# A change to a kernel

A Trainium2 kernel in Tile for eight cores. Each change is traced through the code before it is run; then its result is given, and at the end why.

## The inputs

From the reference program:

~~~python
kernel_name = 'mk_early_fusion_d1_tok_img512_r4_9b5503'
~~~

The reference program's inputs, by name, type and shape, before any split over the cores:

~~~text
x: bfloat16 [16, 3, 224, 224]
txt: bfloat16 [16, 128, 128]
L0_tok_W_main: bfloat16 [64, 768]
L0_tok_b_main: bfloat16 [64]
L0_tok_W_sx: bfloat16 [16, 768]
L0_tok_b_sx: bfloat16 [16]
L0_tok_W_sy: bfloat16 [16, 768]
L0_tok_b_sy: bfloat16 [16]
L0_tok_ln_g: bfloat16 [128]
L0_tok_ln_b: bfloat16 [128]
L0_attn_Wq: bfloat16 [128, 128]
L0_attn_Wk: bfloat16 [128, 128]
L0_attn_Wv: bfloat16 [128, 128]
L0_attn_gn_weight: bfloat16 [128]
L0_attn_gn_bias: bfloat16 [128]
L0_ffn_gate_w: bfloat16 [8, 128]
L0_ffn_w1: bfloat16 [8, 512, 128]
L0_ffn_w2: bfloat16 [8, 128, 512]
L0_ffn_w3: bfloat16 [8, 512, 128]
L0_ffn_sw1: bfloat16 [512, 128]
L0_ffn_sw2: bfloat16 [128, 512]
~~~

## The kernel

This version passes the check below. Lines that stand in the diff are not repeated here, as marked.

~~~python
import numpy as np
import concourse.bass as bass
import concourse.tile as tile
from concourse import mybir
from concourse.libnrt import (
    PhysicalAddress,
    get_dma_mask_from_physical,
    logical_to_physical_core_id,
)
DT = mybir.dt
F32, F32R, BF16, FP16 = DT.float32, DT.float32r, DT.bfloat16, DT.float16
ACTF = mybir.ActivationFunctionType
ALU = mybir.AluOpType
AX = mybir.AxisListType
EPS = 1e-5
S = 324
NI = 196
CK = [(0, 98), (98, 98), (196, 128)]
CAP = 192
HC = 96
NSLOT = 8 * CAP
GROUP = [list(range(8))]
_ALL8 = ("core_a", "core_b", "hbm")
def input_shard_spec():
    return {
        "x": (_ALL8, None, None, None),
        "txt": (_ALL8, None, None),
        "L0_ffn_w1": (_ALL8, None, None),
        "L0_ffn_w2": (_ALL8, None, None),
        "L0_ffn_w3": (_ALL8, None, None),
    }
def _tables():
    D = 128
    sv = (np.arange(0, D, 2, dtype=np.float64) + 0.4 * D) / (1.4 * D)
    sc = sv[None] ** (np.arange(S)[:, None] / 512.0)
    fr = 1.0 / 10000.0 ** (np.arange(64) / 64.0)
    ang = np.arange(S)[:, None] * fr[None]
    sin = np.repeat(np.sin(ang) * sc, 2, -1)
    cos = np.repeat(np.cos(ang) * sc, 2, -1)
    sin[:, 0::2] *= -1.0
    dec = np.broadcast_to(0.9 ** np.arange(S)[None, :], (128, S))
    p = np.arange(128)
    gavg = (p[:, None] // 16 == p[None, :] // 16) / 16.0
    ident = np.eye(128)
    vdec = np.stack([0.9 ** -(float(s0) + p) for s0, _ in CK], 1)
# ... lines 46 to 69 stand in the diff
    with ExitStack() as st:
        P = st.enter_context(tc.tile_pool(name="p", bufs=1))
        W2 = st.enter_context(tc.tile_pool(name="w2", bufs=2))
        R = st.enter_context(tc.tile_pool(name="r", bufs=6, space=bass.MemoryType.PSUM))
        FP = st.enter_context(tc.tile_pool(name="fp", bufs=1, space=bass.MemoryType.PSUM))
        est = ExitStack()
# ... lines 76 to 264 stand in the diff
            last = q == 15
            for b in range(2):
                pr = slice(64 * b, 64 * b + 48)
                if q < 8:
                    nc.tensor.matmul(tko(b, 64, 96, 0, 14, 0, 13), XS[pr, q, :], win(b, 0, 14, 1, 14, q), start=False, stop=False, skip_group_check=True)
                else:
# ... lines 271 to 399 stand in the diff
        mx = small("mx", [128, 6])
        nc.vector.tensor_reduce(mx[:], lgv, AX.X, ALU.max)
        oh = small("oh", [128, 6, 8])
# ... lines 403 to 409 stand in the diff
        ohb = small("ohb", [128, 6, 8], BF16)
        nc.vector.tensor_tensor(ohb[:], pri[:].unsqueeze(1).to_broadcast([128, 6, 8]), mx[:].unsqueeze(2).to_broadcast([128, 6, 8]), ALU.is_equal)
        rk = bank()
        nc.tensor.matmul(rk[:, 0:48], LSTR, ohb[:].rearrange("p j e -> p (j e)"), start=True, stop=False)
        for j in range(5):
            nc.tensor.matmul(
                rk[:, 8 * (j + 1) : 48].rearrange("p (j e) -> p j e", e=8),
                onesb[:],
                ohb[:, j : j + 1, :].to_broadcast([128, 5 - j, 8]),
                start=False,
                stop=(j == 4),
            )
        rkv = rk[:, 0:48].rearrange("p (j e) -> p j e", e=8)
        ok = small("ok", [128, 6, 8])
# ... lines 424 to 430 stand in the diff
        slot = small("slot", [128, 6])
        nc.vector.tensor_reduce(slot[:], sl[:], AX.X, ALU.add)
        nc.vector.tensor_scalar(slot[:], slot[:], -1.0, None, ALU.add)
        xs = L.tile([128, NSLOT], BF16, name="xs")
        PM = [L.tile([128, NSLOT], FP16, name=f"PM{j}") for j in range(6)]
        x2h = P.tile([128, 6, 128], FP16, name="x2h")
        nc.gpsimd.tensor_copy(x2h[:], x2r[:])
        for j in range(6):
            nc.vector.tensor_scalar(PM[j][:], iota[:], slot[:, j : j + 1], None, ALU.is_equal)
        for m in range(3):
            gp = bank()
            for j in range(6):
                nc.tensor.matmul(gp[:], x2r[:, j, :], PM[j][:, 512 * m : 512 * m + 512], start=(j == 0), stop=(j == 5))
            nc.scalar.copy(xs[:, 512 * m : 512 * m + 512], gp[:])
        slb = P.tile([128, 6, 128], FP16, name="slb")
        nc.vector.tensor_copy(slb[:], slot[:].unsqueeze(2).to_broadcast([128, 6, 128]))
        srow = P.tile([96, 2, S], FP16, name="srow")
        for b in range(2):
            rp = bank()
            for ci, (s0, n) in enumerate(CK):
                nc.tensor.matmul(rp[0:96, s0 : s0 + n], slb[0:n, 3 * b + ci, 0:96], id16[0:n, 0:n], start=True, stop=True)
            nc.scalar.copy(srow[:, b, :], rp[0:96, 0:S])
        PT = L.tile([96, 16, 2 * S], FP16, name="PT")
        gt = L.tile([128, 4, 2 * S], BF16, name="gt")
        for c in range(4):
            for b in range(2):
# ... lines 457 to 469 stand in the diff
            for hf in range(2):
                p1, p3 = bank(), bank()
                for i in range(2):
                    c = 2 * hf + i
                    nc.tensor.matmul(p1[:, CAP * i : CAP * i + CAP], WE[:, e, 128 * c : 128 * c + 128], xe, start=True, stop=True)
                for i in range(2):
                    c = 2 * hf + i
                    nc.tensor.matmul(p3[:, CAP * i : CAP * i + CAP], WE[:, e, 512 + 128 * c : 512 + 128 * c + 128], xe, start=True, stop=True)
                sg = W2.tile([128, 2 * CAP], BF16, name="sg", tag="sg")
                nc.scalar.activation(sg[:], p1[:, 0 : 2 * CAP], ACTF.Silu)
                nc.vector.tensor_tensor(hT[:, 2 * hf : 2 * hf + 2, :].rearrange("p a s -> p (a s)"), p3[:, 0 : 2 * CAP], sg[:], ALU.mult)
            yp = bank()
            for hf in range(2):
                for c in range(4):
                    nc.tensor.matmul(yp[0:96, 128 * hf : 128 * hf + 128], hT[:, c, HC * hf : HC * hf + HC], WE[:, e, 1024 + 128 * c : 1024 + 128 * c + 128], start=(c == 0), stop=(c == 3))
# ... lines 485 to 496 stand in the diff
        with tc.collective(replica_groups=GROUP, shared_outs=[recv[:]], sems=2) as cc:
            for arm in tc.SwitchCoreId([mybir.EngineType.Pool]):
                r = arm.logical % 8
                base_l = arm.logical - r
                phys = [logical_to_physical_core_id(base_l + i, arm.node_id_4, trn_type="TRN2") for i in range(8)]
                pa = PhysicalAddress.from_phys(phys[0], node_id=arm.node_id_4)
                if r:
                    m = get_dma_mask_from_physical(arm.pa.phys, phys[0])
                    for b in range(2):
                        cc.remote_dma(recv[:, r, b, :], fin[b][:].rearrange("p j d -> p (j d)"), remote_sem=cc.sems[b], pid=pa.pnc, routing_id=pa.rid, dma_engine_mask=m)
                else:
                    cc.wait_entry_barrier(synchronizes=[recv[:]])
                    tot = sum(bin(get_dma_mask_from_physical(phys[i], phys[0])).count("1") for i in range(1, 8))
                    for b in range(2):
                        cc.wait_inc(cc.sems[b], tot, acquire=[recv[:, :, b, :]])
        for b in range(2):
            nc.sync.dma_start(ov[:, 1:8, b, :], recv[:, 1:8, b, :])
~~~

## The check

Each version is built for the chip and then run in the instruction-level simulator with its race detector on. The run must end, and the outputs must be finite and agree with the reference within bounds. A version can fail by a data race, a semaphore race, a deadlock, NaN or inf, wrong values, a read of memory that it has not written, or a refusal by the build. The simulator fills memory that was never written with NaN and refuses most reads of bytes that still belong to an earlier tile. Tile gives a tile its slot at its first write; tiles of one tag take their slots in the order in which the code first writes them, while other ready work may be reordered; a deadlock over slots is found when the kernel is built.

## Change 1, to the kernel above

~~~diff
--- before.py
+++ after.py
@@ -46,24 +46,25 @@
     phi = ((p % 64 < 48) & (p % 16 >= 8)).astype(float)[:, None]
     plo = ((p % 64 < 48) & (p % 16 < 8)).astype(float)[:, None]
     even = ((p // 16) % 2 == 0).astype(float)[:, None]
-    prow = np.stack([p + 96.0 * k for k in range(16)], 1)
+    prow = np.stack([p + float(HC) * k for k in range(16)], 1)
     valid = np.stack([(p < CK[j % 3][1]).astype(float) for j in range(6)], 1)
-    a = np.concatenate(
-        [cos.T, sin.T, dec, gavg, ident, vdec, phi, plo, even, 1 - even, prow, valid], 1
-    ).astype(np.float32)
+    a1 = np.concatenate([phi, plo, even, 1 - even, prow, valid, vdec, ident - 1.0 / 128, ident - gavg, gavg, ident], 1).astype(np.float32)
+    a2 = np.concatenate([cos.T, sin.T, dec], 1).astype(np.float32)
     cmask = (p[:, None] <= p[None, :]).astype(float)
     bdiag = (p[:, None] // 16 == p[None, :] // 16).astype(float)
     lstrict = (p[:, None] < p[None, :]).astype(float)
-    b = np.concatenate([ident, cmask, bdiag, lstrict], 1).astype(np.float32)
+    b = np.concatenate([cmask, bdiag, lstrict], 1).astype(np.float32)
     iota = np.broadcast_to(np.arange(NSLOT)[None, :], (128, NSLOT)).astype(np.float16)
-    return a, b, iota, np.eye(128).astype(np.float16)
+    return a1, a2, b, iota, np.eye(128).astype(np.float16)
 def kernel(tc, ins, outs):
     import ml_dtypes
     nc = tc.nc
     out = outs[0]
-    ta, tb, tiota, tid16 = _tables()
-    d_a = nc.inline_tensor(ta, name="tab_a")
+    ta1, ta2, tb, tiota, tid16 = _tables()
+    d_a1 = nc.inline_tensor(ta1, name="tab_a1")
+    d_a2 = nc.inline_tensor(ta2, name="tab_a2")
     d_b = nc.inline_tensor(tb.astype(ml_dtypes.bfloat16), name="tab_b")
+    d_idb = nc.inline_tensor(np.eye(128).astype(ml_dtypes.bfloat16), name="tab_idb")
     d_iota = nc.inline_tensor(tiota, name="tab_iota")
     d_id16 = nc.inline_tensor(tid16, name="tab_id16")
     from contextlib import ExitStack
@@ -76,189 +77,277 @@
         E = est.enter_context(tc.tile_pool(name="e", bufs=1))
         def bank(dtype=F32, n=512):
             return R.tile([128, n], dtype, name="bk", tag="bk")
+        nc.scalar.preload_act_table_set("natural_log_exp_and_others")
         X = E.tile([128, 14, 224], BF16, name="X")
-        for c in range(3):
-            for b in range(2):
-                eng = nc.sync if b == 0 else nc.scalar
-                eng.dma_start(X[64 * b + 16 * c : 64 * b + 16 * c + 16, :, :], ins["x"][b, c].rearrange("(n p) w -> p n w", p=16))
         WN = E.tile([96, 4, 16, 16], BF16, name="WN")
-        nc.gpsimd.memset(WN[:, 3, :, :], 0.0)
+        IDB_ = P.tile([128, 128], BF16, name="IDB")
+        IDB = IDB_[:]
+        A1 = P.tile([128, ta1.shape[1]], F32, name="A1")
+        A2 = P.tile([128, 3, S], F32, name="A2")
+        B_ = P.tile([128, 384], BF16, name="B_")
+        txt = P.tile([128, 2, 128], BF16, name="txt")
+        nc.vector.memset(WN[:, 3, :, :], 0.0)
+        def loadx(eng, b, c):
+            eng.dma_start(X[64 * b + 16 * c : 64 * b + 16 * c + 16, :, :], ins["x"][b, c].rearrange("(n p) w -> p n w", p=16))
+        nc.sync.dma_start(IDB_[:], d_idb[:, :])
         nc.scalar.dma_start(WN[0:64, 0:3], ins["L0_tok_W_main"][:, :].rearrange("o (c p q) -> o c p q", c=3, p=16))
         nc.scalar.dma_start(WN[64:80, 0:3], ins["L0_tok_W_sx"][:, :].rearrange("o (c p q) -> o c p q", c=3, p=16))
         wsy = ins["L0_tok_W_sy"][:, :].rearrange("o (c p q) -> o c p q", c=3, p=16)
         for k in range(2):
             nc.scalar.dma_start(WN[80:96, 0:3, 8 * k : 8 * k + 8], wsy[:, :, 8 - 8 * k : 16 - 8 * k])
-        A_ = P.tile([128, ta.shape[1]], F32, name="A_")
-        B_ = P.tile([128, 512], BF16, name="B_")
-        nc.gpsimd.dma_start(B_[:], d_b[:, :])
-        txt = P.tile([128, 2, 128], BF16, name="txt")
+        nc.sync.dma_start(A1[:], d_a1[:, :])
+        for c in range(3):
+            loadx(nc.sync, 0, c)
         nc.gpsimd.dma_start(txt[:], ins["txt"][:, :, :].rearrange("b t d -> t b d"))
+        for c in range(3):
+            loadx(nc.gpsimd if c else nc.scalar, 1, c)
+        nc.sync.dma_start(A2[:], d_a2[:, :].rearrange("p (a s) -> p a s", a=3))
+        rows5 = E.tile([5, 128], BF16, name="rows5")
+        for name, row, lo, hi in [
+            ("L0_tok_b_main", 0, 0, 64),
+            ("L0_tok_b_sx", 0, 64, 80),
+            ("L0_tok_b_sx", 0, 80, 96),
+            ("L0_tok_b_sy", 0, 96, 112),
+            ("L0_tok_b_sy", 0, 112, 128),
+            ("L0_tok_ln_g", 1, 0, 128),
+            ("L0_tok_ln_b", 2, 0, 128),
+            ("L0_attn_gn_weight", 3, 0, 128),
+            ("L0_attn_gn_bias", 4, 0, 128),
+        ]:
+            nc.sync.dma_start(rows5[row : row + 1, lo:hi], ins[name][:].rearrange("(o p) -> o p", o=1))
+        qkv = P.tile([128, 3, 128], BF16, name="qkv")
+        for i, nm in ((1, "L0_attn_Wk"), (0, "L0_attn_Wq"), (2, "L0_attn_Wv")):
+            nc.gpsimd.dma_start(qkv[:, i, :], ins[nm][:, :])
+        nc.sync.dma_start(B_[:], d_b[:, :])
         w1n = E.tile([128, 4, 128], BF16, name="w1n")
         w3n = E.tile([128, 4, 128], BF16, name="w3n")
         w2n = E.tile([128, 512], BF16, name="w2n")
-        nc.sync.dma_start(w1n[:], ins["L0_ffn_w1"][0].rearrange("(c p) d -> p c d", p=128))
-        nc.sync.dma_start(w3n[:], ins["L0_ffn_w3"][0].rearrange("(c p) d -> p c d", p=128))
-        nc.sync.dma_start(w2n[:], ins["L0_ffn_w2"][0])
-        bias = P.tile([128, 8], BF16, name="bias")
-        sm = {"L0_tok_b_main": (0, 0), "L0_tok_ln_g": (0, 1), "L0_tok_ln_b": (0, 2), "L0_attn_gn_weight": (0, 3), "L0_attn_gn_bias": (0, 4)}
-        cols = [
-            ("L0_tok_b_main", 0, 64, 0),
-            ("L0_tok_b_sx", 64, 80, 0),
-            ("L0_tok_b_sx", 80, 96, 0),
-            ("L0_tok_b_sy", 96, 112, 0),
-            ("L0_tok_b_sy", 112, 128, 0),
-            ("L0_tok_ln_g", 0, 128, 1),
-            ("L0_tok_ln_b", 0, 128, 2),
-            ("L0_attn_gn_weight", 0, 128, 3),
-            ("L0_attn_gn_bias", 0, 128, 4),
-        ]
-        for name, lo, hi, c in cols:
-            nc.gpsimd.dma_start(bias[lo:hi, c : c + 1], ins[name][:].rearrange("(p o) -> p o", o=1))
-        nc.sync.dma_start(A_[:], d_a[:, :])
-        qkv = P.tile([128, 3, 128], BF16, name="qkv")
-        for i, nm in enumerate(["L0_attn_Wq", "L0_attn_Wk", "L0_attn_Wv"]):
-            nc.scalar.dma_start(qkv[:, i, :], ins[nm][:, :])
+        nc.gpsimd.dma_start(w1n[:], ins["L0_ffn_w1"][0].rearrange("(c p) d -> p c d", p=128))
+        nc.gpsimd.dma_start(w3n[:], ins["L0_ffn_w3"][0].rearrange("(c p) d -> p c d", p=128))
+        nc.gpsimd.dma_start(w2n[:], ins["L0_ffn_w2"][0])
         gw = P.tile([8, 128], BF16, name="gw")
-        nc.scalar.dma_start(gw[:], ins["L0_ffn_gate_w"][:, :])
+        nc.sync.dma_start(gw[:], ins["L0_ffn_gate_w"][:, :])
         s1n = E.tile([128, 4, 128], BF16, name="s1n")
         s2n = E.tile([128, 512], BF16, name="s2n")
-        nc.gpsimd.dma_start(s1n[:], ins["L0_ffn_sw1"][:, :].rearrange("(c p) d -> p c d", p=128))
-        nc.gpsimd.dma_start(s2n[:], ins["L0_ffn_sw2"][:, :])
+        nc.sync.dma_start(s1n[:], ins["L0_ffn_sw1"][:, :].rearrange("(c p) d -> p c d", p=128))
+        nc.sync.dma_start(s2n[:], ins["L0_ffn_sw2"][:, :])
         iota = P.tile([128, NSLOT], FP16, name="iota")
         nc.sync.dma_start(iota[:], d_iota[:, :])
         id16 = P.tile([128, 128], FP16, name="id16")
         nc.sync.dma_start(id16[:], d_id16[:, :])
-        o = 0
-        COS = A_[:, 0:S]
-        SIN = A_[:, S : 2 * S]
-        DEC = A_[:, 2 * S : 3 * S]
-        o = 3 * S
-        GAVG = A_[:, o : o + 128]
-        ID32 = A_[:, o + 128 : o + 256]
-        o += 256
-        VDEC = A_[:, o : o + 3]
-        PHI = A_[:, o + 3 : o + 4]
-        PLO = A_[:, o + 4 : o + 5]
-        EVEN = A_[:, o + 5 : o + 6]
-        ODD = A_[:, o + 6 : o + 7]
-        PROW = A_[:, o + 7 : o + 23]
-        VALID = A_[:, o + 23 : o + 29]
-        IDB = B_[:, 0:128]
-        CMASK = B_[:, 128:256]
-        BDIAG = B_[:, 256:384]
-        LSTR = B_[:, 384:512]
+        PHI, PLO, EVEN, ODD = (A1[:, i : i + 1] for i in range(4))
+        PROW = A1[:, 4:20]
+        VALID = A1[:, 20:26]
+        VDEC = A1[:, 26:29]
+        CEN, CGR, GAVG, ID32 = (A1[:, 29 + 128 * i : 29 + 128 * i + 128] for i in range(4))
+        CMASK, BDIAG, LSTR = (B_[:, 128 * i : 128 * i + 128] for i in range(3))
         onesr = P.tile([128, 128], F32R, name="onesr")
         ones32 = P.tile([128, 128], F32, name="ones32")
         nc.vector.memset(ones32[:], 1.0 / 128.0)
         nc.vector.tensor_copy(onesr[:], ones32[:])
-        gavr = P.tile([128, 128], F32R, name="gavr")
         onesb = P.tile([128, 128], BF16, name="onesb")
         nc.vector.memset(onesb[:], 1.0)
         epsc = P.tile([128, 1], F32, name="epsc")
         nc.vector.memset(epsc[:], EPS)
-        recv = P.tile([108, 8, 2, 384], BF16, name="recv")
-        nc.gpsimd.memset(recv[:].rearrange("p a b c -> p (a b c)").bitcast(F32), 0.0)
-        WQ = E.tile([96, 16, 2, 64], BF16, name="WQ")
-        wsrc = WN[:].rearrange("o c p q -> o q (c p)")
-        nc.vector.tensor_copy(WQ[:, :, 0, :], wsrc)
-        nc.gpsimd.tensor_copy(WQ[0:96, :, 1, :], wsrc)
         U = E.tile([128, 16, 128], BF16, name="U")
         XS = E.tile([128, 16, 32], BF16, name="XS")
         YS = E.tile([128, 32, 32], BF16, name="YS")
-        nc.gpsimd.memset(U[:, :, 64:96], 0.0)
-        nc.gpsimd.memset(XS[:], 0.0)
-        nc.gpsimd.memset(YS[:], 0.0)
-        for k in range(4):
-            tp = bank()
-            tv = tp[:].rearrange("p (q o) -> p q o", q=4)
-            for i in range(4):
-                nc.tensor.matmul(tv[:, i, 0:96], WQ[:, 4 * k + i, :, :].rearrange("o a b -> o (a b)"), B_[0:96, 0:96], start=True, stop=True)
-            nc.scalar.copy(U[:, 4 * k : 4 * k + 4, 0:64], tv[:, :, 0:64])
-            sx, sy = tv[:, :, 64:80], tv[:, :, 80:96]
-            q0 = 4 * k
-            if k < 2:
-                nc.vector.tensor_copy(U[:, 8 + q0 : 12 + q0, 64:80], sx)
-                nc.vector.tensor_copy(XS[:, 8 + q0 : 12 + q0, 16:32], sx)
-            else:
-                nc.vector.tensor_copy(U[:, q0 - 8 : q0 - 4, 80:96], sx)
-                nc.vector.tensor_copy(XS[:, q0 - 8 : q0 - 4, 0:16], sx)
-            nc.vector.tensor_scalar(U[:, q0 : q0 + 4, 96:112], sy, PHI, None, ALU.mult)
-            nc.vector.tensor_scalar(U[:, q0 : q0 + 4, 112:128], sy, PLO, None, ALU.mult)
-            nc.scalar.activation(YS[:, q0 : q0 + 4, 0:16], sy, ACTF.Copy, scale=PLO)
-            nc.scalar.activation(YS[:, 16 + q0 : 20 + q0, 16:32], sy, ACTF.Copy, scale=PHI)
-        wmine = E.tile([128, 1536], BF16, name="wmine")
-        for g, wsb in enumerate([w1n[:].rearrange("p c d -> p (c d)"), w3n[:].rearrange("p c d -> p (c d)"), w2n[:]]):
-            tp = bank(BF16)
-            for c in range(4):
-                nc.tensor.transpose(tp[:, 128 * c : 128 * c + 128], wsb[:, 128 * c : 128 * c + 128], IDB)
-            nc.vector.tensor_copy(wmine[:, 512 * g : 512 * g + 512], tp[:])
-        WE = P.tile([128, 8, 1536], BF16, name="WE")
-        with tc.collective(replica_groups=GROUP, shared_outs=[WE[:]], sems=1) as cc:
-            inc = cc.remote_dma_broadcast_einops(WE[:], wmine[:], remote_sem=cc.sems[0], repeat="R p f -> S p R f")
-            cc.wait_inc(cc.sems[0], inc, acquire=[WE[:]])
-        sw1T = P.tile([128, 512], BF16, name="sw1T")
-        sw2T = P.tile([128, 512], BF16, name="sw2T")
-        for dst, wsb in ((sw1T, s1n[:].rearrange("p c d -> p (c d)")), (sw2T, s2n[:])):
-            tp = bank(BF16)
-            for c in range(4):
-                nc.tensor.transpose(tp[:, 128 * c : 128 * c + 128], wsb[:, 128 * c : 128 * c + 128], IDB)
-            nc.vector.tensor_copy(dst[:], tp[:])
-        bias32 = P.tile([128, 8], F32, name="bias32")
-        nc.vector.tensor_copy(bias32[:, 0:5], bias[:, 0:5])
-        w32 = P.tile([128, 5, 128], F32, name="w32")
-        nc.scalar.copy(w32[:, 0:3, :], qkv[:])
-        for i in range(2):
-            nc.gpsimd.tensor_copy(w32[:, 3 + i, 0::2], qkv[:, i, 1::2])
-            nc.gpsimd.tensor_copy(w32[:, 3 + i, 1::2], qkv[:, i, 0::2])
-        nc.vector.tensor_copy(gavr[:], GAVG)
-        gsum = P.tile([8, 1], F32, name="gsum")
-        nc.vector.tensor_reduce(gsum[:], gw[:], AX.X, ALU.add)
-        nc.vector.tensor_scalar(gsum[:], gsum[:], 1.0 / 128.0, None, ALU.mult)
-        gc = P.tile([8, 128], F32, name="gc")
-        nc.vector.tensor_scalar(gc[:], gw[:], gsum[:], None, ALU.subtract)
-        gT = P.tile([128, 8], F32, name="gT")
-        tp = bank()
-        nc.tensor.transpose(tp[:, 0:8], gc[:], ID32[0:8, 0:8])
-        nc.vector.tensor_copy(gT[:], tp[:, 0:8])
-        def stats(src_r, sq_r, n, avg):
-            mp, ep = bank(), bank()
-            nc.tensor.matmul(mp[:, 0:n], avg, src_r, start=True, stop=True)
-            nc.tensor.matmul(ep[:, 0:n], avg, sq_r, start=True, stop=True)
-            msq = W2.tile([128, S], F32, name="msq", tag="msq")
-            nc.scalar.activation(msq[:, 0:n], mp[:, 0:n], ACTF.Square)
-            var = W2.tile([128, S], F32, name="var", tag="var")
-            nc.vector.tensor_tensor(var[:, 0:n], ep[:, 0:n], msq[:, 0:n], ALU.subtract)
-            rs = W2.tile([128, S], F32, name="rs", tag="rs")
-            rstd(rs[:, 0:n], var[:, 0:n])
-            return mp, rs
+        nc.vector.memset(U[:, :, 64:96], 0.0)
+        nc.vector.memset(XS[:], 0.0)
+        nc.vector.memset(YS[:], 0.0)
+        VX = P.tile([128, 6, 288], F32, name="VX")
+        nc.gpsimd.memset(VX[:].rearrange("p a b -> p (a b)"), 0.0)
+        class Stream:
+            pass
+        def mkstream(name, n, nb, b0, s0, chunks):
+            s = Stream()
+            s.name, s.n, s.nb, s.b0, s.s0, s.chunks = name, n, nb, b0, s0, chunks
+            for t, dt in (("HT", F32), ("XH", BF16), ("XL", BF16), ("KN", F32), ("Q", F32), ("QE", F32), ("QO", F32)):
+                setattr(s, t, P.tile([128, n], dt, name=f"{t}_{name}"))
+            return s
+        ST = mkstream("t", 256, 2, 0, NI, [(0, 128, 0, 2), (128, 128, 1, 2)])
+        SI = [mkstream(f"i{b}", NI, 1, b, 0, [(0, 98, b, 0), (98, 98, b, 1)]) for b in range(2)]
+        def rows(s, name, dtype=F32, k=1):
+            nm = f"{name}_{'t' if s is ST else 'i'}"
+            return W2.tile([128, k * s.n], dtype, name=nm, tag=nm)
         def rstd(dst, var):
             nc.scalar.activation(dst, var, ACTF.Ln, bias=epsc[:])
             nc.scalar.activation(dst, dst, ACTF.Exp, scale=-0.5)
-        def rows(name, n, dtype=F32):
-            return W2.tile([128, n], dtype, name=name, tag=name)
-        HT = [P.tile([128, S], F32, name=f"HT{b}") for b in range(2)]
-        XT = [P.tile([128, S], F32, name=f"XT{b}") for b in range(2)]
-        def ln1(b, lo, n):
-            h = HT[b][:, lo : lo + n]
-            hr = rows("hr", NI, F32R)
-            sq = rows("sq", NI, F32R)
-            nc.gpsimd.tensor_copy(hr[:, 0:n], h)
-            nc.scalar.activation(sq[:, 0:n], h, ACTF.Square)
-            mp, rs = stats(hr[:, 0:n], sq[:, 0:n], n, onesr[:])
-            c = rows("c", NI)
-            nc.vector.tensor_tensor(c[:, 0:n], h, mp[:, 0:n], ALU.subtract)
-            nc.vector.tensor_tensor(XT[b][:, lo : lo + n], c[:, 0:n], rs[:, 0:n], ALU.mult)
+        def var_rstd(s, sq, avg):
+            vp = bank()
+            nc.tensor.matmul(vp[:, 0 : s.n], avg, sq[:], start=True, stop=True)
+            rs = rows(s, "rs")
+            rstd(rs[:], vp[:, 0 : s.n])
+            return rs
+        def front(s, src, bc):
+            n = s.n
+            cp = bank()
+            nc.tensor.matmul(cp[:, 0:n], CEN, src, start=True, stop=True)
+            sq = rows(s, "sq", F32R)
+            if bc is None:
+                nc.scalar.activation(sq[:], cp[:, 0:n], ACTF.Square)
+            else:
+                nc.scalar.activation(sq[:], cp[:, 0:n], ACTF.Square, bias=bc)
+            yield
+            rs = var_rstd(s, sq, onesr[:])
+            x = rows(s, "x")
+            if bc is None:
+                nc.vector.tensor_tensor(x[:], cp[:, 0:n], rs[:], ALU.mult)
+            else:
+                nc.vector.scalar_tensor_tensor(x[:], cp[:, 0:n], bc, rs[:], ALU.add, ALU.mult)
+            nc.vector.tensor_copy(s.XH[:], x[:])
+            nc.gpsimd.tensor_tensor(s.XL[:], x[:], s.XH[:], ALU.subtract)
+            yield
+            pk, pq, pv = bank(), bank(), bank()
+            for pp, i in ((pk, 1), (pq, 0)):
+                for xx in (s.XH, s.XL):
+                    for a, w in enumerate((qkv[:, i, :], qkvs[:, i, :])):
+                        nc.tensor.matmul(pp[:, a * n : a * n + n], w, xx[:], start=(a == 0 and xx is s.XH), stop=(xx is s.XL), skip_group_check=True)
+            for xx in (s.XH, s.XL):
+                for k, (c0, m, b, ci) in enumerate(s.chunks):
+                    nc.tensor.matmul(pv[0:m, 128 * k : 128 * k + 128], xx[:, c0 : c0 + m], qkv[:, 2, :], start=(k == 0 and xx is s.XH), stop=(xx is s.XL), skip_group_check=True)
+            cs = A2[:, 0:2, s.s0 : s.s0 + n // s.nb]
+            if s.nb == 2:
+                cs = cs.unsqueeze(2).to_broadcast([128, 2, 2, 128])
+            def split(ap):
+                if s.nb == 2:
+                    return ap.rearrange("p (a b t) -> p a b t", a=2, b=2)
+                return ap.rearrange("p (a t) -> p a t", a=2)
+            abk = rows(s, "abk", k=2)
+            nc.vector.tensor_tensor(split(abk[:]), split(pk[:, 0 : 2 * n]), cs, ALU.mult)
+            abq = rows(s, "abq", k=2)
+            nc.vector.tensor_tensor(split(abq[:]), split(pq[:, 0 : 2 * n]), cs, ALU.mult)
+            s.R = rows(s, "r")
+            nc.gpsimd.tensor_tensor(s.R[:], abq[:, 0:n], abq[:, n : 2 * n], ALU.add)
+            yield
+            kc = bank()
+            nc.tensor.matmul(kc[:, 0:n], CGR, abk[:, 0:n], start=True, stop=False)
+            nc.tensor.matmul(kc[:, 0:n], CGR, abk[:, n : 2 * n], start=False, stop=True)
+            ksq = rows(s, "sq", F32R)
+            nc.scalar.activation(ksq[:], kc[:, 0:n], ACTF.Square)
+            yield
+            krs = var_rstd(s, ksq, gavr[:])
+            nc.vector.scalar_tensor_tensor(s.KN[:], kc[:, 0:n], bias32[:, 3:4], krs[:], ALU.mult, ALU.mult)
+            nc.gpsimd.tensor_scalar(s.KN[:], s.KN[:], 1.0, bias32[:, 4:5], ALU.mult, ALU.add)
+            for k, (c0, m, b, ci) in enumerate(s.chunks):
+                vt = VX[0:m, 3 * b + ci, :].rearrange("p (r x) -> p r x", r=2)[:, :, 0:128].rearrange("p r (g h) -> p r g h", g=4)[:, :, :, 0:16]
+                nc.scalar.activation(vt, pv[0:m, 128 * k : 128 * k + 128].rearrange("p (g r h) -> p r g h", g=4, r=2), ACTF.Copy, scale=VDEC[0:m, ci : ci + 1])
+            yield
+        def query(s):
+            q = rows(s, "qs")
+            nc.scalar.activation(q[:], s.R[:], ACTF.Silu)
+            dec = A2[:, 2, s.s0 : s.s0 + s.n // s.nb]
+            if s.nb == 2:
+                nc.vector.tensor_tensor(s.Q[:].rearrange("p (b t) -> p b t", b=2), q[:].rearrange("p (b t) -> p b t", b=2), dec.unsqueeze(1).to_broadcast([128, 2, 128]), ALU.mult)
+            else:
+                nc.vector.tensor_tensor(s.Q[:], q[:], dec, ALU.mult)
+            nc.gpsimd.tensor_scalar(s.QE[:], s.Q[:], EVEN, 1.0, ALU.mult, ALU.mult)
+            nc.gpsimd.tensor_scalar(s.QO[:], s.Q[:], ODD, 1.0, ALU.mult, ALU.mult)
+        ops = [FP.tile([128, 512], F32, name=f"op{b}", tag=f"fp{b}") for b in range(2)]
+        opened = [False, False]
+        def residual(s, c0, m, b, ci):
+            s0 = CK[ci][0]
+            for xx in (s.XH, s.XL):
+                nc.tensor.matmul(ops[b][:, s0 : s0 + m], IDB, xx[:, c0 : c0 + m], start=not opened[b], stop=False, skip_group_check=True)
+                opened[b] = True
+        def scores(s, c0, m, b, ci):
+            sc = W2.tile([128, 2, 4, 128], F32, name="sc", tag="sc", bufs=3)
+            sps = [bank(), bank()]
+            for half in range(2):
+                for w in range(2):
+                    g = 2 * half + w
+                    for par, qq in enumerate((s.QE, s.QO)):
+                        o = (2 * half + par) * m
+                        nc.tensor.matmul(
+                            sps[w][0:m, o : o + m], s.KN[32 * g : 32 * g + 32, c0 : c0 + m], qq[32 * g : 32 * g + 32, c0 : c0 + m],
+                            start=True, stop=True, skip_group_check=True,
+                        )
+            for w in range(2):
+                nc.vector.tensor_tensor(
+                    sc[0:m, w, :, 0:m],
+                    sps[w][0:m, 0 : 4 * m].rearrange("p (k s) -> p k s", k=4),
+                    CMASK[0:m, 0:m].unsqueeze(1).to_broadcast([m, 4, m]),
+                    ALU.mult,
+                )
+            return sc
+        def attend(sc, m, b, ci, last):
+            s0 = CK[ci][0]
+            for par in range(2):
+                for g in range(4):
+                    nc.tensor.matmul(
+                        ops[b][32 * g : 32 * g + 32, s0 : s0 + m],
+                        VX[0:m, 3 * b + ci, 128 * par + 32 * g : 128 * par + 32 * g + 32],
+                        sc[0:m, g % 2, 2 * (g // 2) + par, 0:m],
+                        start=False, stop=(last and par == 1), skip_group_check=True,
+                    )
+        def states(b):
+            s = SI[b]
+            ktp = bank()
+            for k in range(2):
+                nc.tensor.transpose(ktp[0:98, 128 * k : 128 * k + 128], s.KN[:, 98 * k : 98 * k + 98], ID32)
+            kt = rows(s, "kt", k=2)
+            nc.scalar.copy(kt[0:98, 0:256], ktp[0:98, 0:256])
+            stp = bank()
+            def vfull(ci):
+                return VX[0:98, 3 * b + ci, :].rearrange("p (r x) -> p r x", r=2)[:, :, 0:128].rearrange("p r (g h) -> p g r h", g=4)[:, :, :, 0:16]
+            for k in range(2):
+                for j in range(k + 1):
+                    nc.tensor.matmul(stp[:, 128 * k : 128 * k + 128], kt[0:98, 128 * j : 128 * j + 128], vfull(j), start=(j == 0), stop=(j == k))
+            ss = W2.tile([128, 2, 128], F32, name="ss", tag="ss")
+            nc.vector.tensor_tensor(ss[:], stp[:, 0:256].rearrange("p (k d) -> p k d", k=2), BDIAG.unsqueeze(1).to_broadcast([128, 2, 128]), ALU.mult)
+            return ss
+        def cross(ss, s, c0, m, b, ci):
+            s0 = CK[ci][0]
+            for g in range(4):
+                nc.tensor.matmul(
+                    ops[b][32 * g : 32 * g + 32, s0 : s0 + m],
+                    ss[:, ci - 1, 32 * g : 32 * g + 32],
+                    s.Q[:, c0 : c0 + m],
+                    start=False, stop=True, skip_group_check=True,
+                )
         for b in range(2):
             tp = bank()
             nc.tensor.matmul(tp[:, 0:128], txt[:, b, :], IDB, start=True, stop=True)
-            nc.scalar.copy(HT[b][:, NI:S], tp[:, 0:128])
-            ln1(b, NI, 128)
+            nc.scalar.copy(ST.HT[:, 128 * b : 128 * b + 128], tp[:, 0:128])
+        WQ = E.tile([96, 16, 2, 64], BF16, name="WQ")
+        wsrc = WN[:].rearrange("o c p q -> o q (c p)")
+        for dup in range(2):
+            nc.vector.tensor_copy(WQ[:, 0:8, dup, :], wsrc[:, 0:8, :])
+            nc.scalar.copy(WQ[:, 8:16, dup, :], wsrc[:, 8:16, :])
+        qkvs = P.tile([128, 2, 128], BF16, name="qkvs")
+        for i in (1, 0):
+            nc.gpsimd.tensor_copy(qkvs[:, i, 0::2], qkv[:, i, 1::2])
+            nc.gpsimd.tensor_copy(qkvs[:, i, 1::2], qkv[:, i, 0::2])
+        gavr = P.tile([128, 128], F32R, name="gavr")
+        nc.gpsimd.tensor_copy(gavr[:], GAVG)
+        tft = front(ST, ST.HT[:], None)
+        next(tft)
+        for k in range(2):
+            tp = bank(BF16, 1024)
+            tv = tp[:, 0:768].rearrange("p (q o) -> p q o", q=8)
+            for i in range(8):
+                nc.tensor.transpose(tv[:, i, :], WQ[:, 8 * k + i, :, :].rearrange("o a b -> o (a b)"), IDB_[0:96, 0:96])
+            sx, sy = tv[:, :, 64:80], tv[:, :, 80:96]
+            q0 = 8 * k
+            nc.vector.tensor_copy(U[:, q0 : q0 + 8, 0:64], tv[:, :, 0:64])
+            if k == 0:
+                nc.vector.tensor_copy(U[:, 8:16, 64:80], sx)
+                nc.scalar.copy(XS[:, 8:16, 16:32], sx)
+            else:
+                nc.vector.tensor_copy(U[:, 0:8, 80:96], sx)
+                nc.scalar.copy(XS[:, 0:8, 0:16], sx)
+            nc.vector.tensor_scalar(U[:, q0 : q0 + 8, 96:112], sy, PHI, None, ALU.mult)
+            nc.vector.tensor_scalar(U[:, q0 : q0 + 8, 112:128], sy, PLO, None, ALU.mult)
+            nc.scalar.activation(YS[:, q0 : q0 + 8, 0:16], sy, ACTF.Copy, scale=PLO)
+            nc.scalar.activation(YS[:, 16 + q0 : 24 + q0, 16:32], sy, ACTF.Copy, scale=PHI)
+        bias32 = P.tile([128, 8], F32, name="bias32")
+        next(tft)
         tk = [bank(), bank()]
         def win(b, nh0, nh1, nw0, nw1, q):
             return X[64 * b : 64 * b + 48, nh0:nh1, 16 * nw0 + q : 16 * (nw1 - 1) + q + 1 : 16]
         def tko(b, lo, hi, nh0, nh1, nw0, nw1):
             return tk[b][lo:hi, 0:NI].rearrange("p (n w) -> p n w", n=14)[:, nh0:nh1, nw0:nw1]
-        for q in range(16):
+        def tokenize(q):
             for b in range(2):
                 nc.tensor.matmul(tko(b, 0, 128, 0, 14, 0, 14), U[64 * b : 64 * b + 48, q, :], win(b, 0, 14, 0, 14, q), start=(q == 0), stop=False, skip_group_check=True)
         for q in range(16):
@@ -271,129 +360,123 @@
                     nc.tensor.matmul(tko(b, 64, 96, 0, 14, 1, 14), XS[pr, q, :], win(b, 0, 14, 0, 13, q), start=False, stop=last, skip_group_check=True)
                 nc.tensor.matmul(tko(b, 96, 128, 0, 13, 0, 14), YS[pr, q, :], win(b, 1, 14, 0, 14, q), start=False, stop=False, skip_group_check=True)
                 nc.tensor.matmul(tko(b, 96, 128, 1, 14, 0, 14), YS[pr, 16 + q, :], win(b, 0, 13, 0, 14, q), start=False, stop=last, skip_group_check=True)
+        for q in range(8):
+            tokenize(q)
+        tp = bank()
+        nc.tensor.matmul(tp[:, 0:5], rows5[:], IDB_[0:5, 0:5], start=True, stop=True)
+        nc.vector.tensor_copy(bias32[:, 0:5], tp[:, 0:5])
+        tp = bank()
+        nc.tensor.matmul(tp[:, 0:1], CEN, bias32[:, 2:3], start=True, stop=True)
+        nc.vector.tensor_copy(bias32[:, 5:6], tp[:, 0:1])
+        next(tft)
+        for q in range(8, 16):
+            tokenize(q)
+        next(tft)
+        wmine = E.tile([128, 1536], BF16, name="wmine")
+        for g, wsb in enumerate([w1n[:].rearrange("p c d -> p (c d)"), w3n[:].rearrange("p c d -> p (c d)"), w2n[:]]):
+            tp = bank(BF16, 1024)
+            for c in range(4):
+                nc.tensor.transpose(tp[:, 128 * c : 128 * c + 128], wsb[:, 128 * c : 128 * c + 128], IDB)
+            nc.scalar.copy(wmine[:, 512 * g : 512 * g + 512], tp[:, 0:512])
+        WE = P.tile([128, 8, 1536], BF16, name="WE")
+        with tc.collective(replica_groups=GROUP, shared_outs=[WE[:]], sems=1) as cc:
+            inc = cc.remote_dma_broadcast_einops(WE[:], wmine[:], remote_sem=cc.sems[0], repeat="R p f -> S p R f")
+            cc.wait_inc(cc.sems[0], inc, acquire=[WE[:]])
+        z = [None, None]
+        def tokln(s):
+            b = s.b0
+            t = rows(s, "t")
+            nc.vector.tensor_scalar(t[:], tk[b][:, 0:NI], bias32[:, 0:1], None, ALU.add)
+            cp = bank()
+            nc.tensor.matmul(cp[:, 0:NI], CEN, t[:], start=True, stop=True)
+            sq = rows(s, "sq", F32R)
+            nc.scalar.activation(sq[:], cp[:, 0:NI], ACTF.Square)
+            yield
+            rs = var_rstd(s, sq, onesr[:])
+            z[b] = rows(s, "z")
+            nc.vector.scalar_tensor_tensor(z[b][:], cp[:, 0:NI], bias32[:, 1:2], rs[:], ALU.mult, ALU.mult)
+            nc.gpsimd.tensor_scalar(s.HT[:], z[b][:], 1.0, bias32[:, 2:3], ALU.mult, ALU.add)
+            yield
+        g0, g1 = tokln(SI[0]), tokln(SI[1])
+        next(g0)
+        next(g1)
+        next(tft)
+        next(g0)
+        next(g1)
+        sw1T = P.tile([128, 512], BF16, name="sw1T")
+        sw2T = P.tile([128, 512], BF16, name="sw2T")
+        for dst, wsb in ((sw1T, s1n[:].rearrange("p c d -> p (c d)")), (sw2T, s2n[:])):
+            tp = bank(BF16, 1024)
+            for c in range(4):
+                nc.tensor.transpose(tp[:, 128 * c : 128 * c + 128], wsb[:, 128 * c : 128 * c + 128], IDB)
+            nc.scalar.copy(dst[:], tp[:, 0:512])
         est.close()
         L = st.enter_context(tc.tile_pool(name="l", bufs=1, reuse_waits="tile"))
-        for b in range(2):
-            tks = tk[b][:, 0:NI]
-            t = rows("t", NI)
-            nc.scalar.activation(t[:], tks, ACTF.Identity, bias=bias32[:, 0:1])
-            tr = rows("tr", NI, F32R)
-            nc.vector.tensor_scalar(tr[:], tks, bias32[:, 0:1], None, ALU.add)
-            sq = rows("sqt", NI, F32R)
-            nc.scalar.activation(sq[:], tks, ACTF.Square, bias=bias32[:, 0:1])
-            mp, rs = stats(tr[:], sq[:], NI, onesr[:])
-            c = rows("ct", NI)
-            nc.vector.tensor_tensor(c[:], t[:], mp[:, 0:NI], ALU.subtract)
-            nc.vector.scalar_tensor_tensor(c[:], c[:], bias32[:, 1:2], rs[:, 0:NI], ALU.mult, ALU.mult)
-            nc.scalar.activation(HT[b][:, 0:NI], c[:], ACTF.Identity, bias=bias32[:, 2:3])
-            ln1(b, 0, NI)
+        f0 = front(SI[0], z[0][:], bias32[:, 5:6])
+        f1 = front(SI[1], z[1][:], bias32[:, 5:6])
+        for _ in range(3):
+            next(f0)
+            next(f1)
+        for _ in range(2):
+            next(f0)
+            next(f1)
+        for s in (SI[0], SI[1], ST):
+            query(s)
+        nc.scalar.preload_act_table_set("natural_log_exp_and_others")
+        gsum = P.tile([8, 1], F32, name="gsum")
+        gc = P.tile([8, 128], F32, name="gc")
+        gT = P.tile([128, 8], F32, name="gT")
+        nc.vector.tensor_reduce(gsum[:], gw[:], AX.X, ALU.add)
+        nc.vector.tensor_scalar(gsum[:], gsum[:], 1.0 / 128.0, None, ALU.mult)
+        nc.vector.tensor_scalar(gc[:], gw[:], gsum[:], None, ALU.subtract)
+        tp = bank()
+        nc.tensor.transpose(tp[:, 0:8], gc[:], ID32[0:8, 0:8])
+        nc.vector.tensor_copy(gT[:], tp[:, 0:8])
         H2 = [P.tile([128, S], F32, name=f"H2_{b}") for b in range(2)]
         X2 = P.tile([128, 2, S], BF16, name="X2")
-        for b in range(2):
-            xt = XT[b]
-            def proj(i):
-                pp = bank()
-                nc.tensor.matmul(pp[:, 0:S], w32[:, i, :], xt[:], start=True, stop=True)
-                return pp
-            def rope(i):
-                p0, p1 = proj(i), proj(3 + i)
-                a = rows("ra", S)
-                nc.vector.tensor_tensor(a[:], p0[:, 0:S], COS, ALU.mult)
-                bb = rows("rb", S)
-                nc.vector.tensor_tensor(bb[:], p1[:, 0:S], SIN, ALU.mult)
-                r = rows("rr", S)
-                nc.gpsimd.tensor_tensor(r[:], a[:], bb[:], ALU.add)
-                return r
-            qr = rope(0)
-            q = rows("q", S)
-            nc.scalar.activation(q[:], qr[:], ACTF.Silu)
-            qe, qo = rows("qe", S), rows("qo", S)
-            nc.gpsimd.tensor_scalar(qe[:], q[:], EVEN, None, ALU.mult)
-            nc.gpsimd.tensor_scalar(qo[:], q[:], ODD, None, ALU.mult)
-            k = rope(1)
-            mp = bank()
-            nc.tensor.matmul(mp[:, 0:S], GAVG, k[:], start=True, stop=True)
-            kc = rows("kc", S)
-            nc.vector.tensor_tensor(kc[:], k[:], mp[:, 0:S], ALU.subtract)
-            ksq = rows("ksq", S, F32R)
-            nc.scalar.activation(ksq[:], kc[:], ACTF.Square)
-            vp = bank()
-            nc.tensor.matmul(vp[:, 0:S], gavr[:], ksq[:], start=True, stop=True)
-            krs = rows("krs", S)
-            rstd(krs[:], vp[:, 0:S])
-            kn = rows("kn", S)
-            nc.vector.scalar_tensor_tensor(kn[:], kc[:], bias32[:, 3:4], krs[:], ALU.mult, ALU.mult)
-            nc.vector.tensor_scalar(kn[:], kn[:], bias32[:, 4:5], None, ALU.add)
-            vx = [None] * 3
-            for ci, (s0, n) in enumerate(CK):
-                vps = bank()
-                nc.tensor.matmul(vps[0:n, 0:128], xt[:, s0 : s0 + n], w32[:, 2, :], start=True, stop=True)
-                vt = W2.tile([128, 2, 4, 32], F32, name=f"vx{ci}", tag=f"vx{ci}")
-                nc.gpsimd.memset(vt[:], 0.0)
-                vv = vps[0:n, 0:128].rearrange("p (g h) -> p g h", g=4)
-                for par in range(2):
-                    nc.scalar.activation(vt[0:n, par, :, 16 * par : 16 * par + 16], vv[:, :, 16 * par : 16 * par + 16], ACTF.Copy, scale=VDEC[0:n, ci : ci + 1])
-                vx[ci] = vt
-            stp = bank()
-            states = [None]
-            kt = []
-            for ci in range(2):
-                s0, n = CK[ci]
-                ktp = bank()
-                nc.tensor.transpose(ktp[0:n, 0:128], kn[:, s0 : s0 + n], ID32)
-                kts = rows(f"kts{ci}", 128)
-                nc.scalar.copy(kts[0:n, :], ktp[0:n, 0:128])
-                kt.append(kts)
-                for cj in range(ci + 1):
-                    nj = CK[cj][1]
-                    for par in range(2):
-                        nc.tensor.matmul(
-                            stp[:, 128 * ci : 128 * ci + 128],
-                            kt[cj][0:nj, :],
-                            vx[cj][0:nj, par].rearrange("p g h -> p (g h)"),
-                            start=(cj == 0 and par == 0),
-                            stop=(cj == ci and par == 1),
-                        )
-                ss = rows(f"st{ci}", 128)
-                nc.vector.tensor_tensor(ss[:], stp[:, 128 * ci : 128 * ci + 128], BDIAG, ALU.mult)
-                states.append(ss)
-            op = bank()
-            for ci, (s0, n) in enumerate(CK):
-                sc = W2.tile([128, 4, 2, 128], F32, name="sc", tag="sc")
-                for g in range(4):
-                    sp = bank()
-                    spv = sp[:, 0:256].rearrange("p (r s) -> p r s", r=2)
-                    for par, qq in enumerate((qe, qo)):
-                        nc.tensor.matmul(spv[0:n, par, 0:n], kn[32 * g : 32 * g + 32, s0 : s0 + n], qq[32 * g : 32 * g + 32, s0 : s0 + n], start=True, stop=True)
-                    nc.vector.tensor_tensor(sc[0:n, g, :, 0:n], spv[0:n, :, 0:n], CMASK[0:n, 0:n].unsqueeze(1).to_broadcast([n, 2, n]), ALU.mult)
-                for g in range(4):
-                    oo = op[32 * g : 32 * g + 32, s0 : s0 + n]
-                    if ci:
-                        nc.tensor.matmul(oo, states[ci][:, 32 * g : 32 * g + 32], q[:, s0 : s0 + n], start=True, stop=False, skip_group_check=True)
-                    for par in range(2):
-                        nc.tensor.matmul(oo, vx[ci][0:n, par, g, :], sc[0:n, g, par, 0:n], start=(ci == 0 and par == 0), stop=(par == 1), skip_group_check=True)
-            a1 = rows("a1", S)
-            nc.vector.tensor_tensor(a1[:], op[:, 0:S], DEC, ALU.mult)
-            nc.gpsimd.tensor_tensor(a1[:], a1[:], xt[:], ALU.add)
-            nc.vector.scalar_tensor_tensor(H2[b][:], a1[:], 0.0, HT[b][:], ALU.max, ALU.add)
+        sc_t = [None, None]
+        for b in range(2):
+            s = SI[b]
+            for ch in s.chunks:
+                residual(s, *ch)
+            residual(ST, *ST.chunks[b])
+        sst = [None, None]
+        for b in range(2):
+            sst[b] = states(b)
+        for b in range(2):
+            s = SI[b]
+            sc0 = scores(s, *s.chunks[0])
+            sc1 = scores(s, *s.chunks[1])
+            attend(sc0, 98, b, 0, True)
+            sc2 = scores(ST, *ST.chunks[b])
+            cross(sst[b], s, *s.chunks[1])
+            attend(sc1, 98, b, 1, True)
+            nc.vector.scalar_tensor_tensor(H2[b][:, 0:NI], ops[b][:, 0:NI], 0.0, s.HT[:], ALU.max, ALU.add)
+            cross(sst[b], ST, *ST.chunks[b])
+            attend(sc2, 128, b, 2, True)
+            nc.vector.scalar_tensor_tensor(H2[b][:, NI:S], ops[b][:, NI:S], 0.0, ST.HT[:, 128 * b : 128 * b + 128], ALU.max, ALU.add)
         lg = bank()
         x2r = P.tile([128, 6, 128], BF16, name="x2r")
         for b in range(2):
-            h2r = rows("h2r", S, F32R)
-            sq = rows("sq2", S, F32R)
-            nc.gpsimd.tensor_copy(h2r[:], H2[b][:])
-            nc.scalar.activation(sq[:], H2[b][:], ACTF.Square)
             for ci, (s0, n) in enumerate(CK):
                 j = 3 * b + ci
                 nc.tensor.matmul(lg[:, 8 * j : 8 * j + 8], H2[b][:, s0 : s0 + 128], gT[:], start=True, stop=True)
-            mp, rs = stats(h2r[:], sq[:], S, onesr[:])
-            c = rows("c2", S)
-            nc.vector.tensor_tensor(c[:], H2[b][:], mp[:, 0:S], ALU.subtract)
-            nc.vector.tensor_tensor(X2[:, b, :], c[:], rs[:, 0:S], ALU.mult)
-            xp = bank(BF16)
+        def ln2(b):
+            cp = bank()
+            nc.tensor.matmul(cp[:, 0:S], CEN, H2[b][:], start=True, stop=True)
+            sq = W2.tile([128, S], F32R, name="sq2", tag="sq2")
+            nc.scalar.activation(sq[:], cp[:, 0:S], ACTF.Square)
+            vp = bank()
+            nc.tensor.matmul(vp[:, 0:S], onesr[:], sq[:], start=True, stop=True)
+            rs = W2.tile([128, S], F32, name="rs2", tag="rs2")
+            rstd(rs[:], vp[:, 0:S])
+            nc.vector.tensor_tensor(X2[:, b, :], cp[:, 0:S], rs[:], ALU.mult)
+            xp = bank(BF16, 1024)
             for ci, (s0, n) in enumerate(CK):
                 nc.tensor.transpose(xp[:, 128 * ci : 128 * ci + 128], X2[:, b, s0 : s0 + 128], IDB)
             nc.scalar.copy(x2r[:, 3 * b : 3 * b + 3, :], xp[:, 0:384].rearrange("p (a d) -> p a d", a=3))
+        for b in range(2):
+            ln2(b)
         lgv = lg[:, 0:48].rearrange("p (j e) -> p j e", e=8)
         def small(name, shape, dtype=F32):
             return P.tile(shape, dtype, name=name)
@@ -403,7 +486,7 @@
         nc.vector.tensor_tensor(oh[:], lgv, mx[:].unsqueeze(2).to_broadcast([128, 6, 8]), ALU.is_ge)
         pri = small("pri", [128, 8])
         for e in range(8):
-            nc.gpsimd.memset(pri[:, e : e + 1], float(8 - e))
+            nc.vector.memset(pri[:, e : e + 1], float(8 - e))
         nc.vector.tensor_tensor(oh[:], oh[:], pri[:].unsqueeze(1).to_broadcast([128, 6, 8]), ALU.mult)
         nc.vector.tensor_reduce(mx[:], oh[:], AX.X, ALU.max)
         nc.vector.tensor_tensor(mx[:], mx[:], VALID, ALU.mult)
@@ -424,7 +507,7 @@
         nc.vector.scalar_tensor_tensor(ok[:], rkv, float(CAP), ohb[:], ALU.is_lt, ALU.mult)
         base = small("base", [128, 8])
         for e in range(8):
-            nc.gpsimd.memset(base[:, e : e + 1], float(e * CAP + 1))
+            nc.vector.memset(base[:, e : e + 1], float(e * CAP + 1))
         sl = small("sl", [128, 6, 8])
         nc.vector.tensor_tensor(sl[:], rkv, base[:].unsqueeze(1).to_broadcast([128, 6, 8]), ALU.add)
         nc.vector.tensor_tensor(sl[:], sl[:], ok[:], ALU.mult)
@@ -457,13 +540,21 @@
                 gp = bank()
                 nc.tensor.matmul(gp[:, 0:S], sw1T[:, 128 * c : 128 * c + 128], X2[:, b, :], start=True, stop=True)
                 nc.scalar.activation(gt[:, c, S * b : S * b + S], gp[:, 0:S], ACTF.Gelu)
-        fp = [FP.tile([108, 3, 128], F32, name=f"fp{b}") for b in range(2)]
+        fpt = [FP.tile([128, 512], F32, name=f"fq{b}", tag=f"fp{b}") for b in range(2)]
+        fp = [fpt[b][0:108, 0:384].rearrange("p (j d) -> p j d", j=3) for b in range(2)]
+        recv = P.tile([108, 8, 2, 384], BF16, name="recv")
+        nc.gpsimd.memset(recv[:].rearrange("p a b c -> p (a b c)").bitcast(F32), 0.0)
         for b in range(2):
             for j in range(3):
                 nc.tensor.matmul(fp[b][:, j, :], H2[b][:, j::3], ID32, start=(j == 0), stop=False, skip_group_check=True)
                 for c in range(4):
                     nc.tensor.matmul(fp[b][:, j, :], gt[:, c, S * b + j : S * b + S : 3], sw2T[:, 128 * c : 128 * c + 128], start=False, stop=False, skip_group_check=True)
         ys = P.tile([96, 16, 128], BF16, name="ys")
+        def scatter(e):
+            for b in range(2):
+                for j in range(3):
+                    for kk in (2 * e, 2 * e + 1):
+                        nc.tensor.matmul(fp[b][:, j, :], PT[:, kk, S * b + j : S * b + S : 3], ys[:, kk, :], start=False, stop=(kk == 15), skip_group_check=True)
         for e in range(8):
             hT = W2.tile([128, 4, CAP], BF16, name="hT", tag="hT")
             xe = xs[:, CAP * e : CAP * e + CAP]
@@ -485,12 +576,12 @@
             nc.scalar.copy(ys[:, 2 * e : 2 * e + 2, :], yp[0:96, 0:256].rearrange("p (a d) -> p a d", a=2))
             for hf in range(2):
                 nc.vector.tensor_scalar(PT[:, 2 * e + hf, :], srow[:].rearrange("p b s -> p (b s)"), PROW[0:96, 2 * e + hf : 2 * e + hf + 1], None, ALU.is_equal)
+            if e:
+                scatter(e - 1)
         fin = [P.tile([108, 3, 128], BF16, name=f"fin{b}") for b in range(2)]
-        for b in range(2):
-            for j in range(3):
-                for kk in range(16):
-                    nc.tensor.matmul(fp[b][:, j, :], PT[:, kk, S * b + j : S * b + S : 3], ys[:, kk, :], start=False, stop=(kk == 15), skip_group_check=True)
-            nc.scalar.copy(fin[b][:], fp[b][:])
+        scatter(7)
+        for b in range(2):
+            nc.scalar.copy(fin[b][:], fp[b])
         ov = out[:, :, :].rearrange("(r b) (p j) d -> p r b (j d)", b=2, j=3)
         for b in range(2):
             nc.sync.dma_start(ov[:, 0, b, :], fin[b][:].rearrange("p j d -> p (j d)"))
~~~

### Trace

1. Hunks, in order.
 - Tables: `A_` is split into `A1` (541 columns) and `A2` (3 x 324). `B_` loses ident, now `IDB_`. CEN and CGR are new.
 - Loads: new queues, and `rows5` replaces nine bias columns.
 - New `VX`, streams `ST`/`SI`, and the generators `front` and `tokln`, with W2 tags ending `_t`/`_i`.
 - Tokenizer: the main loop becomes `def tokenize(q)`, called in two halves after the shift loop. PSUM tiles `tk[0]` and `tk[1]`.
 - Attention: `ops` in FP tags `fp0`/`fp1`, `sc` with 3 slots, score banks `sps`.
 - `ln2`, then the `pri` and `base` memsets on VectorE.
 - Tail: `recv` moves late, `fpt` shares the `fp{b}` tags, and `scatter(e)` is pipelined.

2. Table indices. `a1` is phi, plo, even, odd (columns 0..3), prow 4..19, valid 20..25, vdec 26..28, then four 128-wide blocks from 29: ident-1/128, ident-gavg, gavg, ident. The slices `PROW = A1[:, 4:20]`, `VDEC = A1[:, 26:29]` and `29 + 128 * i` agree, and 29 + 512 = 541. `A2` holds COS, SIN, DEC. `float(HC)` is 96, as before. Closed.

3. `rows5` is transposed by `matmul(tp[:, 0:5], rows5[:], IDB_[0:5, 0:5])`: K = 5, giving [128, 5]. Row 0 is filled by 0:64, 64:80, 80:96, 96:112 and 112:128, so every byte is written. `bias32[:, 5:6]` is written before `front` of the image streams uses it. Closed.

4. Does PSUM fit? R has six 2 KiB slots (`bank(BF16, 1024)` is also 2 KiB) and FP has two: 8 banks.
 Live R tiles at the tight points:
 - Third `next(tft)`: pk, pq, pv plus tk0, tk1 is 5.
 - Fourth: pv, kc, tk0, tk1 is 4, and a `wmine` bank makes 5.
 - Tokln: pv, kc, tk0, tk1, cp0 is 5. cp1 makes 6, while the two tk tiles end at the `t` reads.
 - Image fronts: pv0, pv1, kc0, kc1, vp is 5.
 No wait closes a cycle. `fq{b}` waits for the last read of `op{b}`, which gives `H2`; that read needs nothing from `fq{b}`. Closed.

5. SBUF in bytes per partition, tiles padded to 32.
 - P: about 92,816, with WE 24,576, recv 12,288, streams 15,808 and VX 6,912.
 - W2: 2 x 25,472 plus 3 x 4,096 is 63,232.
 - L: 3,072 + 18,432 + 20,736 + 5,184 is 47,424.
 The sum is 203,472 against about 208 KiB. E is smaller than L and is closed first. It fits.

6. Tokenizer order, from the printed lines. The before version ran `for q in range(16): for b in range(2): matmul(tko(b, 0, 128, ...), U..., start=(q == 0))` first, and the shift loop after it. In the new text the first loop header is replaced by `def tokenize(q):`, which emits nothing at that point.
 The context line `for q in range(16):` keeps its eight-space indent, so it is outside the function. Its body (`last = q == 15`, XS matmuls, YS matmuls) is emitted at once. Only after it come `for q in range(8): tokenize(q)` and later `for q in range(8, 16): tokenize(q)`.

7. Run by hand for b = 0.
 - First emitted matmul: shift loop q = 0, `tko(0, 64, 96, 0, 14, 0, 13)`, XS, `start=False`. YS q = 0 follows into partitions 96..127, also `start=False`.
 - Middle, q = 8: XS into window columns 1..13. Last, q = 15: `stop=last`.
 - Then `tokenize(0)`: output partitions 0..127 and all 14 x 14 columns, `start=True`.
 - Then q = 1..15 with `start=False`.
 Does `start=True` keep the earlier sums? The Trainium skill (PSUM) says such a matmul clears the written-bits of the bank over the quadrants it writes and overwrites the elements it addresses. It addresses all 196 columns of all four quadrants, so every XS and YS contribution is erased.

8. Could the scheduler put `tokenize(0)` first? All these matmuls run on TensorE and write the same tile. The write-after-write dependency follows the order in which the code writes, and nothing states the reverse. b = 1 is the same in `tk[1]`.

9. Effect. `tokln` reads `tk[b][:, 0:NI]`. Partitions 64..95 lack the neighbouring-patch half of the sx kernels, and 96..127 lack the shifted half of the sy kernels, since `U` holds only the in-patch halves. Half of the 128 token features lose part of their input, and the error passes through the layer norm, attention and routing. The numbers stay finite.

10. Does the first shift matmul fail sooner? It writes a fresh slot with `start=False`. Where an earlier tile of that slot left bits set, such as the text `tp` on columns 0..127, the matmul adds to that tile's data; elsewhere it overwrites. Whether the simulator counts this internal add as a refused stale read is not settled by the code. If it does not, the sum is finite and is then erased. A stale-read refusal is therefore possible, while the loss is certain.

11. Score banks: `sps[0]` takes g = 0 and g = 2, different row tiles in one bank. The Trainium skill (PSUM) warns of collisions there. Between them stand two g = 1 matmuls on one row group. The TensorE page states matmuls complete in program order. With g = 1's pair serial on its row group, g = 0 has ended before g = 2 starts. The same holds for g = 1 and g = 3. Closed on that reasoning.

12. `VX`: the view writes V at 32g..32g+15 for r = 0 and at 144+32g for r = 1. `attend` reads 128·par+32g, width 32, so par 1 sees zeros and then V. The gpsimd memset covers the rest. `residual` opens each bank once, and later columns find clear bits. Closed.

13. Legality: GpSimd operands are all SBUF (such as `abq`, `x`, `z`, `KN`), and each VectorE operation takes at most one PSUM tensor. `scatter(7)` precedes the `fin` copies, and kk = 15 carries `stop`. Closed.

14. Ranking: the certain fault is step 7, where `start=(q == 0)` arrives after the shift contributions and wipes them. The possible one is the stale accumulation of step 10. The forecast is a run that ends with finite outputs that disagree with the reference.

Verdict before the run: it gives wrong values (chance of passing: 4 in 100).

### Result

The version read memory that it had not written, or went out of bounds.

~~~text
concourse.bass_interp.WorkerFailure: Worker process crashed during simulation: 1 (exit code 1), 2 (exit code 1), 3 (exit code 1), 4 (exit code 1), 5 (exit code 1), 6 (exit code 1), 7 (exit code 1), 8 (exit code 1)
Worker 1 raised RuntimeError: Attempt to read data for psum tensor bk_266 (id: 9) accessed memory that's potentially conflicting with
- bk_202 (line 79, id: 3)
(The other workers' errors are in this exception's `raised`, and on stderr.)
~~~

## Trying a fix

Steps 6, 7 and 10 found it: the shift loop runs before `tokenize(0)`, so a fresh `tk` bank meets `start=False` first. Likely `bk_266` (id 9) is `tk[0]`, adding onto `bk_202` (id 3), a text `tp` six `bank()` calls earlier. The opening `start=True` must come first.

~~~diff
--- before.py
+++ after.py
@@ -351,5 +351,5 @@
             for b in range(2):
                 nc.tensor.matmul(tko(b, 0, 128, 0, 14, 0, 14), U[64 * b : 64 * b + 48, q, :], win(b, 0, 14, 0, 14, q), start=(q == 0), stop=False, skip_group_check=True)
-        for q in range(16):
+        def shifted(q):
             last = q == 15
             for b in range(2):
@@ -372,4 +372,6 @@
         for q in range(8, 16):
             tokenize(q)
+        for q in range(16):
+            shifted(q)
         next(tft)
         wmine = E.tile([128, 1536], BF16, name="wmine")
~~~

Each `tk` bank now opens with `tokenize(0)` over all 128 partitions and 196 columns; the XS and YS sums follow and end with `stop=last`. The two-part tokenizer stays. No tile or byte is added, and the first-write order of the bank tiles is unchanged, so no slot deadlock is expected. Later code was perhaps never reached: the row tiles sharing `sps` banks and the numeric bounds remain the main risks, and they look smaller than the chance of a pass. Chance of passing: 86 in 100.

The patched version failed with a data race.

~~~text
concourse.bass_interp.WorkerRaceCondition: Worker process crashed during simulation: 1 (exit code 1), 2 (exit code 1), 3 (exit code 1), 5 (exit code 1), 6 (exit code 1), 7 (exit code 1), 8 (exit code 1)
Worker 1 raised bass_rust.PsumBankConflict: PSUM bank conflict (core 0): PE WRITE(bk_667) and the earlier PE WRITE(bk_667) both use PSUM bank 3, partitions 0-31, and nothing orders them: the earlier instruction is PE instruction #463 and engine PE is only synchronized with PE instructions through #458. PSUM collision: two Tensor Engine matmuls from different row tiles (stationary operands at SBUF partitions 0 and 64, tiling mode 32x128) write the same PSUM bank quadrant (partitions 0-97 and 0-97) without ordering. The PE array runs different row tiles of one tiling mode concurrently; on trn2 t [cut]
[cut]
~~~

### A second try, on top of the first

The first fault is gone: the run passes the token banks, and a second fault it hid shows, which step 11 closed wrongly. Both writes in worker 1's message, whose end is cut, are to `bk_667` in bank 3, from stationary rows 0 and 64; partitions 0-97 mean m = 98. `sps[w]` takes g = w and g = w + 2, so `sps[0]` gets `KN` rows 0 and 64. The earlier write is PE #463, but PE is synchronized only through #458; queue order does not separate row tiles, and the g = 1 pair adds no wait. `sps[1]` mixes rows 32 and 96 likewise. The line `sps = [bank(), bank()]` set it off. Each g needs its own bank, as before the change. Of the other row-tiled matmuls, each `tk[b]` keeps one row start.

~~~diff
--- before.py
+++ after.py
@@ -253,19 +253,20 @@
         def scores(s, c0, m, b, ci):
             sc = W2.tile([128, 2, 4, 128], F32, name="sc", tag="sc", bufs=3)
-            sps = [bank(), bank()]
+            sps = [bank() for _ in range(4)]
             for half in range(2):
                 for w in range(2):
                     g = 2 * half + w
                     for par, qq in enumerate((s.QE, s.QO)):
-                        o = (2 * half + par) * m
+                        o = par * m
                         nc.tensor.matmul(
-                            sps[w][0:m, o : o + m], s.KN[32 * g : 32 * g + 32, c0 : c0 + m], qq[32 * g : 32 * g + 32, c0 : c0 + m],
+                            sps[g][0:m, o : o + m], s.KN[32 * g : 32 * g + 32, c0 : c0 + m], qq[32 * g : 32 * g + 32, c0 : c0 + m],
                             start=True, stop=True, skip_group_check=True,
                         )
-            for w in range(2):
+            for g in range(4):
+                h = 2 * (g // 2)
                 nc.vector.tensor_tensor(
-                    sc[0:m, w, :, 0:m],
-                    sps[w][0:m, 0 : 4 * m].rearrange("p (k s) -> p k s", k=4),
-                    CMASK[0:m, 0:m].unsqueeze(1).to_broadcast([m, 4, m]),
+                    sc[0:m, g % 2, h : h + 2, 0:m],
+                    sps[g][0:m, 0 : 2 * m].rearrange("p (k s) -> p k s", k=2),
+                    CMASK[0:m, 0:m].unsqueeze(1).to_broadcast([m, 2, m]),
                     ALU.mult,
                 )
~~~

Each score bank now holds one row tile, and its slot's next writer waits for the VectorE read. Four of the six R slots serve one chunk, and each is freed by a mask product that needs only its own bank and an `sc` slot, so no cycle over slots appears. `sc` keeps its layout, so `attend` still indexes it correctly. The remaining risk is code after attention that has not been shown to run, and the numeric bounds. Chance of passing: 86 in 100.

The patched version passed the check.

The pass confirms both repairs together; the patched version was not run on a chip. The pass alone does not show that the first refusal was the `tk[0]` add; the ids in its message, set against the `bank()` calls, do. Both cure: `tokenize(0)` opens each token bank, and each g has its own score bank. Given up: two score banks per chunk become four, and two mask products become four. The two-part tokenizer and three `sc` slots stay. No further place needs mending.

## Why change 1 failed

A `start=False` matmul adds wherever the written-bits are set, by the Trainium skill (PSUM), and the first text matmul had set those of columns 0 to 127 in all quadrants. The simulator refuses most reads of an earlier tile's bytes, this add's among them. Before the change the U loop, with `start=(q == 0)` over all 196 columns, stood ahead of the shift loop and protected it.

The second rule is from the same page: different row tiles may not write one bank and quadrant at the same time, and software must order them. Between two TensorE writes to one bank of one tile, as here, Tile adds nothing beyond queue order. One `sp` per g protected the scores.

On a chip the late `start=True` would, by code order, overwrite the stale sum and every shift contribution, leaving finite wrong tokens.

The trace in hindsight. Steps 6 to 9 found the lines and the lost contributions. Steps 10 and 14 went wrong. Step 10 rightly gave the text `tp` as an example of an earlier tile with bits set, but said that a refusal "is not settled by the code". The message settles it: the six `bank` tiles before `tk[0]` are two text `tp`, `cp`, two WQ `tp` and `vp`, so `bk_202` (id 3), six ids before `bk_266` (id 9), is the first text `tp`, whose bytes `tk[0]` took. The check's text says that most such reads are refused, and the stale add precedes `tokenize(0)`, so the refusal ends the run before the wipe can show. Step 14 ranked the stale add below the wipe, and the verdict of wrong values followed from that.

Step 11 named the right lines and then closed them. Completion in program order is not an ordering of writes from different row tiles, and the matmuls of g = 1 between them wait for nothing. The run after the first try showed this fault, which the first refusal had hidden. A slip without effect: step 1's "nine bias columns" were nine loads into five columns.

To carry over. When an edit moves a `start=True` matmul behind accumulating ones, check which earlier tiles of the pool could have held the slot, since the first `start=False` matmul may add to their bytes. That add is met before the later overwrite shows as wrong values. When an edit merges PSUM tiles, check that no two row tiles of one tiling mode write one quadrant of a bank unless a wait or an explicit drain orders the writes; queue order does not separate them.
